# A change to a kernel

A Trainium2 kernel in raw Bass. Each change is traced through the code before it is run; then its result is given, and at the end why.

## The inputs

From the reference program:

~~~python
kernel_name = 'mk_seq_postln_d2_jaxref_r8_347a53'
~~~

The reference program's inputs, by name, type and shape:

~~~text
L0_attn_x: float32 [16, 256, 128]
L0_attn_ln1_g: float32 [128]
L0_attn_ln1_b: float32 [128]
L0_attn_w_qkv: float32 [128, 384]
L0_attn_b_qkv: float32 [384]
L0_attn_w_out: float32 [128, 128]
L0_attn_b_out: float32 [128]
L0_attn_ln2_g: float32 [128]
L0_attn_ln2_b: float32 [128]
L0_attn_w1: float32 [128, 512]
L0_attn_b1: float32 [512]
L0_attn_w2: float32 [512, 128]
L0_attn_b2: float32 [128]
L0_ffn_gate_weight: float32 [8, 128]
L0_ffn_w1: float32 [8, 512, 128]
L0_ffn_b1: float32 [8, 512]
L0_ffn_w2: float32 [8, 128, 512]
L0_ffn_b2: float32 [8, 128]
L1_attn_Wq: float32 [128, 128]
L1_attn_Wk: float32 [128, 128]
L1_attn_Wv: float32 [128, 128]
L1_attn_Wo: float32 [128, 128]
L1_attn_bo: float32 [128]
L1_ffn_gate_w: float32 [128, 8]
L1_ffn_w1: float32 [8, 128, 512]
L1_ffn_b1: float32 [8, 512]
L1_ffn_w2: float32 [8, 512, 128]
L1_ffn_b2: float32 [8, 128]
~~~

## The kernel

This version passes the check below. Parts that the changes do not touch are left out, as marked.

~~~python
import concourse.bass as bass
from concourse import mybir
from contextlib import ExitStack
P = 128
NB, TB, C = 16, 256, 128
T = NB * TB
NT = T // P
H, HD = 16, 8
BK = 64
E, F = 8, 512
FB = F // P
CT = 512
NC_ = T // CT
# ... lines 14 to 16 left out
ROW = C + 6
ROWS_OF = T
BLANKS = 9
NROWS = BLANKS * NC_ * 4 * P
BLANK = 131360.0
BLOCK = 2 * P
NBLK = (2 * T + E * (BLOCK - 1)) // BLOCK
WS = 64.0
# ... lines 25 to 37 left out
class Tally:
    def __init__(self, eng, sem, per, b):
        self.eng, self.sem, self.per, self.b, self.n = eng, sem, per, b, 0
    def inc(self, ins):
        ins.then_inc(self.sem, 1)
        self.n += 1
    def wait(self):
        self.eng.wait_ge(self.sem, self.b * self.per + self.n)
    def link(self, ins):
        self.inc(ins)
        self.wait()
class Turn:
    def __init__(self, i, off):
        self.n, self.p, self.half = i * 2 + off, off % 2, i + off // 2
        self.first = isinstance(i, int) and i * 2 + off < 1
        self.early = isinstance(i, int) and i * 2 + off < 2
def wait(eng, sem, value):
    if isinstance(value, int) and value <= 0:
        return
    eng.wait_ge(sem, value)
# ... lines 58 to 67 left out
    def sb(self, name, shape, dt=F32):
        return self.ctx.enter_context(self.nc.sbuf_tensor(f"{self.tag}__{name}", shape, dt))
    def ps(self, name, shape, dt=F32):
        return self.ctx.enter_context(self.nc.psum_tensor(f"{self.tag}__{name}", shape, dt))
    def sem(self, name):
        self.sems.append(self.nc.alloc_semaphore(f"{self.tag}__{name}"))
        return self.sems[-1]
PACKS = {
# ... lines 76 to 82 left out
    "d32": (F32, (("b1", ((E + 1) * FB,)), ("cols", (4,)), ("b2", (E,)), ("bitf", (15,)), ("bits", (45,)))),
# ... lines 84 to 103 left out
PARTS_0 = [
    [("scores", 2, 0), ("vproj", 2, 0), ("shift", 3, 1), ("lift", 1, 0), ("weights", 3, 0), ("values", 4, 3),
# ... lines 106 to 113 left out
def parts_0(step):
    for s in range(NB + STAGES_0 - 1):
        for part in PARTS_0:
            for what, stage, k in part:
                if what == "lift":
                    if s > 0:
# ... lines 120 to 126 stand in the diff
        wq, wk, wv, wo = f32["wq"], f32["wk"], f32["wv"], f32["wo"]
        cols = f32["cols"]
# ... lines 129 to 134 stand in the diff
        half = m.sb("half", [P, 2])
        rstd = m.sb("rstd", [P, 2])
        hn = m.sb("hn", [P, 2, C])
# ... lines 138 to 159 left out
        loaded = m.sem("loaded")
# ... lines 161 to 165 left out
        rstd_done = m.sem("rstd_done")
        pool_ln = m.sem("pool_ln")
        passed_pool, passed_dve = m.sem("passed_pool"), m.sem("passed_dve")
        hn_done = m.sem("hn_done")
# ... lines 170 to 196 left out
        def _(sp):
            sp.dma_start(x[:, 0:4, :], d["x"][:, 0:4, :]).then_inc(x_first, 16)
            for dst, src in ((a32[:], d["a32"]), (ident[:], d["ident"]), (a16[:], d["a16"]), (abf[:], d["abf"]),
                             (bo[:], d["b_out"].to_broadcast([P, C])), (bv[:], d["b_v"]),
                             (ks[0][:, :, 0:BK], d["kpad"]), (ks[1][:, :, 0:BK], d["kpad"]),
                             (ks[2][:, :, 0:BK], d["kpad"]),
# ... lines 203 to 208 stand in the diff
            for v in va:
                pool.memset(v[:], 0.0)
            pool.memset(hT[:, 0:BK], 0.0)
            pool.memset(mpad[:], 0.0).then_inc(cleared, 1)
            pool.wait_ge(cleared, 1)
# ... lines 214 to 219 stand in the diff
                    pool.wait_ge(var_done, n + 1)
                    settle(pool, passed_pool)
                    t = Tally(pool, pool_ln, 1, n)
                    t.link(pool.tensor_scalar(rstd[:], mv[:, :, 1], EPS, 1.0, ALU.add, ALU.mult))
                    pool.tensor_tensor(rstd[:], rstd[:], half[:], ALU.pow).then_inc(rstd_done, 1)
                if what == "norm":
                    rows_landed(pool, n)
                    for a in range(2):
                        ins = pool.tensor_tensor(keep["xs"][:, 2 * n + a, :], x[:, 2 * n + a, :], bo[:], ALU.add)
# ... lines 229 to 239 left out
        def _(act):
            act.wait_ge(loaded, 16 * LOADS)
            act.wait_ge(cleared, 4)
            def step(what, n, k):
                if what == "lift":
# ... lines 245 to 278 left out
        def _(dve):
            dve.wait_ge(loaded, 16 * LOADS)
            dve.wait_ge(cleared, 4)
            def step(what, n, k):
                if what == "stats":
                    rows_landed(dve, n)
                    wait(dve, rstd_done, n)
                    t = Tally(dve, ln, 3, n)
                    for a in range(2):
                        t.inc(dve.bn_stats(st[:, a, :], x[:, 2 * n + a, :]))
                    t.wait()
                    settle(dve, passed_dve)
                    t.inc(dve.bn_aggr(mv[:, 0, :], st[:, 0, :]))
                    dve.bn_aggr(mv[:, 1, :], st[:, 1, :]).then_inc(var_done, 1)
                if what == "norm":
                    wait(dve, lift_full, n)
                    dve.wait_ge(rstd_done, n + 1)
                    dve.tensor_scalar(hn[:, 0, :], x[:, 2 * n, :], mv[:, 0, 0:1], rstd[:, 0:1],
                                      ALU.subtract, ALU.mult)
                    dve.tensor_scalar(hn[:, 1, :], x[:, 2 * n + 1, :], mv[:, 1, 0:1], rstd[:, 1:2],
                                      ALU.subtract, ALU.mult).then_inc(hn_done, 1)
                if what == "low":
                    dve.wait_ge(high_done, n + 1)
                    for a in range(2):
                        ins = dve.scalar_tensor_tensor(out=low[:, a, :], in0=WA[:, a * TB:(a + 1) * TB],
                                                       scalar=cols[:, 2 + a:3 + a], in1=high[:, a, :],
                                                       op0=ALU.add, op1=ALU.subtract)
# ... lines 306 to 317 left out
                if what == "mpad":
# ... lines 319 to 323 left out
                    dve.tensor_tensor(mpad[:, k, :, :, 25], mx[:, k], mpad[:, k, :, :, 24],
                                      ALU.subtract).then_inc(mpad_done, 1)
                if what == "shift":
                    dve.wait_ge(mt_full, n * 2 + k + 1)
                    wait(dve, st_full, n * 8 - 4 + 4 * k)
                    dve.tensor_tensor(q2[:, k], qs[n % 2][:, :, k * P:(k + 1) * P], MT,
                                      ALU.subtract).then_inc(mt_free, 1)
                if what == "back":
# ... lines 332 to 337 left out
                    ins = dve.tensor_tensor(ob[n % 2][:, k, :].rearrange("p (a g e) -> p g a e", a=4, g=4),
                                            o4[:, :, :, 0:HD], rc4[:, :, :, None].to_broadcast([P, 4, 4, HD]),
                                            ALU.mult)
                    ins.then_inc(back_free, 1)
                if what == "output":
# ... lines 343 to 345 left out
                    x1, xs = keep["x1"][:, 2 * n:2 * n + 2, :], keep["xs"][:, 2 * n:2 * n + 2, :]
                    t.inc(dve.tensor_tensor(x1, WB[:, 0:TB].rearrange("p (t c) -> p t c", t=2), xs, ALU.add))
                    t.wait()
                    dve.tensor_tensor(xs, x1, x[:, 2 * n:2 * n + 2, :], ALU.add).then_inc(x1_done, 1)
            parts_0(step)
        @block.tensor
        def _(pe):
            pe.wait_ge(loaded, 16 * LOADS)
# ... lines 354 to 357 left out
            def step(what, n, k):
                if what == "lift":
                    wait(pe, lift_free, n)
                    wait(pe, proj_free, min(n * 4 - 1, NB * 4))
                    if n < NB:
                        pe.wait_ge(hn_done, n + 1)
                        for a in range(2):
                            ins = pe.transpose(WA[:, a * P:(a + 1) * P], hn[:, a, :], ident[:])
# ... lines 366 to 454 left out
M_JOBS = NC_
PAIRS_0 = NC_ * E
JOBS = M_JOBS + PAIRS_0
COUNT_0 = M_JOBS + 2
ROUNDS = 15
FOLD_0 = COUNT_0 + ROUNDS + 6
SPARE = 6
G_RING = 8
BEGIN, END = -4, JOBS + 3
def job(s):
    return ("m", s, 0) if s < M_JOBS else ("e", (s - M_JOBS) // E, (s - M_JOBS) % E)
def is_pair(s):
    return M_JOBS <= s < JOBS
# ... lines 468 to 475 stand in the diff
        out += [(s, s - 1)]
        if raw_pair(s) is not None:
            out += [(s, raw_pair(s))]
    return out
def places_0():
# ... lines 481 to 483 left out
    opens = {j for k, j in enumerate(order) if all(chunk(i) != chunk(j) for i in order[:k])}
    closes = {j: s for k, (s, j) in enumerate(folds_0()) if all(chunk(i) != chunk(j) for i in order[k + 1:])}
    ended = {s + 1: chunk(j) for j, s in closes.items()}
    return place, opens, set(closes), ended
def uses_0(ended):
    left, right = [], []
    for s in range(BEGIN, END):
        if 0 <= s - 1 < M_JOBS:
            left.append(("post", s - 1))
        if s in ended:
            left.append(("epost", ended[s]))
        if 0 <= s - 2 < M_JOBS:
            right.append(("turn", s - 2))
            left.append(("logits", s - 2))
        if 0 <= s + 3 < M_JOBS:
            right.append(("lift", s + 3))
        if 0 <= s - COUNT_0 <= ROUNDS + 1:
            left.append(("sum", s - COUNT_0))
        if s == COUNT_0 + ROUNDS + 2:
            left.append(("gates", 0))
    return {u: k for k, u in enumerate(left)}, {u: k for k, u in enumerate(right)}
def dense_0(nc, d, keep, gates, rows):
    with ExitStack() as ctx:
        m = Mem(nc, ctx, "d")
        d32, f32 = unpacked(m, "d32")
        b1, cols, b2, bitf = f32["b1"], f32["cols"], f32["b2"], f32["bitf"]
        bits = f32["bits"].bitcast(U32)
        xh, xl = m.sb("xh", [P, T], F16), m.sb("xl", [P, T], F16)
        w1h, w1l, w2h, w2l = (m.sb(n, [P, (E + 1) * FB * P], F16) for n in ("w1h", "w1l", "w2h", "w2l"))
        stage = m.sb("stage", [P, 2, 2, FB * P])
        hf = m.sb("hf", [P, 2, FB, CT])
# ... lines 515 to 521 stand in the diff
        st0 = m.sb("st0", [P, 4, 6])
        mv0 = m.sb("mv0", [P, 4, 2])
        rstd0 = m.sb("rstd0", [P, 4])
        st = m.sb("st", [P, 4, 6])
        mv = m.sb("mv", [P, 4, 2])
        rstd = m.sb("rstd", [P, 4])
        r = m.sb("r", [P, 4, C])
        hn = m.sb("hn", [P, 4, C])
        h2 = m.sb("h2", [P, CT])
# ... lines 531 to 538 stand in the diff
        below = m.sb("below", [P, 3, N])
        ones = m.sb("ones", [P, P])
        cnt = m.sb("cnt", [P, 3])
        neg = m.sb("neg", [P, 1])
# ... lines 543 to 548 left out
        add = m.sb("add", [P, 1], U32)
        kth = m.sb("kth", [P, 1])
        gt = m.sb("gt", [P, N])
        gT = m.sb("gT", [P, 2, P])
        HB = m.ps("HB", [P, 4, CT])
# ... lines 554 to 560 stand in the diff
        s_ = {n: m.sem(n) for n in names.split()}
        for p in range(2):
            s_["wl%d" % p] = m.sem("wl%d" % p)
        for p in range(G_RING):
            s_["g_in%d" % p] = m.sem("g_in%d" % p)
        place, opens, closes, ended = places_0()
        left, right = uses_0(ended)
        order = [j for _, j in folds_0()]
        xa, xs, x1, ident = keep["xa"], keep["xs"], keep["x1"], keep["ident"]
        def toks(c):
            return slice(c * CT, (c + 1) * CT)
# ... lines 572 to 576 left out
        def raw(s):
            i = s - M_JOBS
# ... lines 579 to 581 left out
            v = (x1 if i < NC_ else xs)[:, tiles(i % NC_), :]
            return v.rearrange("p a c -> p (a c)")
        def left_full(eng, *use):
            eng.wait_ge(s_["pb_full"], left[use] + 1)
        def right_full(eng, *use):
            eng.wait_ge(s_["qb_full"], right[use] + 1)
        block = ctx.enter_context(nc.Block())
        @block.sync
        def _(sp):
            sp.dma_start(d32[:], d["d32"]).then_inc(s_["loaded"], 16)
            for j in range(E + 1):
                wait(sp, s_["w_done"], j - 1)
# ... lines 594 to 604 stand in the diff
            sp.wait_ge(s_["sent"], 16)
            for k, j in enumerate(order):
                _, c, e = job(j)
# ... lines 608 to 617 stand in the diff
            for s in range(BEGIN, END):
                c = s + 2
                if 0 <= c < M_JOBS:
                    pool.wait_ge(s_["xh0_done"], c + 1)
                    pool.tensor_tensor(xl[:, toks(c)], h2[:], xh[:, toks(c)], ALU.subtract).then_inc(s_["xl0_done"], 1)
                if 0 <= s - 1 < M_JOBS or s in ended:
# ... lines 624 to 626 left out
                    t.link(pool.tensor_scalar(rstd[:], mv[:, :, 1], EPS, 1.0, ALU.add, ALU.mult))
                    pool.tensor_tensor(rstd[:], rstd[:], half[:], ALU.pow).then_inc(s_["rstd_done"], 1)
                    done += 1
                c = s + 4
                if 0 <= c < M_JOBS:
                    pool.wait_ge(s_["var0_done"], c + 1)
                    settle(pool, s_["passed_pool"])
                    t = Tally(pool, s_["pool0"], 1, c)
                    t.link(pool.tensor_scalar(rstd0[:], mv0[:, :, 1], EPS, 1.0, ALU.add, ALU.mult))
                    pool.tensor_tensor(rstd0[:], rstd0[:], half[:], ALU.pow).then_inc(s_["rstd0_done"], 1)
                c = s - 2
                if 0 <= c < M_JOBS:
                    pool.wait_ge(s_["xh1_done"], c + 1)
                    pool.tensor_tensor(xl[:, toks(c)], xT[:], xh[:, toks(c)], ALU.subtract).then_inc(s_["xl1_done"], 1)
        @block.scalar
        def _(act):
            act.wait_ge(s_["loaded"], 16)
            def hidden(j):
# ... lines 645 to 647 left out
                for f in range(FB):
# ... lines 649 to 651 left out
                    act.activation(hf[:, q, f], HB[:, f], gelu, scale=1.0 / WS,
# ... lines 653 to 658 left out
            def split(j):
                act.wait_ge(s_["wl%d" % (j % 2)], 32 * (j // 2 + 1))
                e = (j + E) % (E + 1)
                for a, w in enumerate((w1h, w2h)):
                    ins = act.activation(w[:, e * CT:(e + 1) * CT], stage[:, j % 2, a], ACT.Copy, scale=WS)
                ins.then_inc(s_["w_high"], 1)
            for s in range(BEGIN, END):
                c = s - 1
                if 0 <= c < M_JOBS:
                    act.wait_ge(s_["y_full"], c + 1)
                    wait(act, s_["pb_full"], left[("post", c - 2)] + 1 if c >= 2 else 0)
                    act.activation(accm[:, c % 2], YB[:, c % 2], ACT.Identity, scale=1.0 / WS,
                                   bias=cols[:, 2:3]).then_inc(s_["yf%d" % (c % 2)], 1)
                c = s + 2
                if 0 <= c < M_JOBS:
                    right_full(act, "lift", c)
                    wait(act, s_["xl0_done"], c)
                    act.activation(h2[:], QB[:], ACT.Identity, scale=cols[:, 0:1],
                                   bias=cols[:, 1:2]).then_inc(s_["qb_free"], 1)
                    act.wait_ge(s_["qb_free"], right[("lift", c)] + 1)
                    act.activation(xh[:, toks(c)], h2[:], ACT.Copy).then_inc(s_["xh0_done"], 1)
                if s == BEGIN:
# ... lines 681 to 684 left out
                if 0 <= c < M_JOBS:
                    right_full(act, "turn", c)
# ... lines 687 to 692 left out
                if 0 <= s - 4 < E:
                    split(s - 3)
        @block.vector
# ... lines 696 to 703 stand in the diff
            sums = Tally(dve, s_["fold_own"], 0, 0)
            def low(j, i):
                q, f = j % 2, slice(2 * i, 2 * i + 2)
                dve.wait_ge(s_["hi_done"], 2 * j + i + 1)
                wait(dve, s_["y_full"], j - 1)
                dve.tensor_tensor(hl[:, q, f], hf[:, q, f], hh[:, q, f], ALU.subtract).then_inc(s_["lo%d_done" % i], 1)
            def count(n):
# ... lines 711 to 713 left out
                ins.then_inc(s_["counted"], 1)
            def search(k):
                if k == 0:
                    own.wait()
                    dve.tensor_scalar(below[:, 0], L, 0.0, None, ALU.is_lt, ALU.add,
                                      accum_out=cnt[:, 0:1]).then_inc(s_["counted"], 1)
                    return
                left_full(dve, "sum", k - 1)
                if k == 1:
                    dve.tensor_scalar(neg[:], PB[:, 0:1], float(KEEP_FROM), None,
# ... lines 724 to 729 left out
                elif k <= ROUNDS + 1:
                    dve.tensor_scalar(fits[:], PB[:, 0:3], rank[:], None, ALU.is_le, ALU.add,
# ... lines 732 to 735 left out
                if k <= ROUNDS:
                    own.link(dve.tensor_tensor(cand[:], found[:].to_broadcast([P, 3]), bits[:, 3 * k - 3:3 * k],
                                               ALU.bitwise_or))
                    count(3)
                elif k == ROUNDS + 1:
                    own.link(dve.tensor_scalar(cand[:, 0:1], found[:], 1, None, ALU.bitwise_or))
                    count(1)
                else:
                    dve.tensor_scalar(add[:], PB[:, 0:1], rank[:], None, ALU.is_le).then_inc(s_["pb_free"], 1)
# ... lines 745 to 748 left out
                    dve.scalar_tensor_tensor(out=gt[:].rearrange("p (e t) -> p e t", e=E), in0=Let, scalar=kth[:],
                                             in1=Let, op0=ALU.is_ge, op1=ALU.mult).then_inc(s_["counted"], 1)
            def fold(j):
# ... lines 752 to 758 stand in the diff
                    dve.wait_ge(s_["y_full"], j + 1)
                    ins = dve.scalar_tensor_tensor(out=to, in0=YB[:, j % 2], scalar=b2s[:, e:e + 1],
                                                   in1=G[:, k % G_RING], op0=ALU.add, op1=ALU.mult)
# ... lines 762 to 764 left out
                    dve.wait_ge(s_["yf%d" % (j % 2)], j // 2 + 1)
                    dve.sem_inc(s_["g_used"], 1)
                else:
# ... lines 768 to 774 stand in the diff
                    else:
                        sums.link(ins)
            closed = 0
            for s in range(BEGIN, END):
                c = s - 3
                if 0 <= c < M_JOBS:
                    left_full(dve, "logits", c)
                    ins = dve.tensor_copy(keep["logits"][:, tiles(c), :],
                                          PB[:, 0:4 * E].rearrange("p (a e) -> p a e", a=4))
# ... lines 784 to 789 stand in the diff
                    search(s - COUNT_0)
                if s == COUNT_0 + ROUNDS + 3:
                    left_full(dve, "gates", 0)
                    dve.tensor_scalar(gT[:].rearrange("p a b -> p (a b)"), PB[:, 0:N], 1.0 / WS, None,
                                      ALU.mult).then_inc(s_["gt_done"], 1)
                    dve.sem_inc(s_["pb_free"], 1)
                if kept_raw(s - 1):
                    dve.wait_ge(s_["y_full"], s)
                    e = job(s - 1)[2]
                    dve.tensor_scalar(raw(s - 1), YB[:, (s - 1) % 2], b2s[:, e:e + 1], None,
                                      ALU.add).then_inc(s_["yf%d" % ((s - 1) % 2)], 1)
                elif is_pair(s - 1):
                    fold(s - 1)
                post = ("post", s - 1) if 0 <= s - 1 < M_JOBS else ("epost", ended[s]) if s in ended else None
# ... lines 804 to 809 stand in the diff
                    dve.wait_ge(s_["pb_free"], left[post] + 1)
                    for a in range(4):
                        norms.inc(dve.bn_stats(st[:, a, :], r[:, a, :]))
                    norms.wait()
                    settle(dve, s_["passed_dve"])
                    for a in range(4):
                        ins = dve.bn_aggr(mv[:, a, :], st[:, a, :])
# ... lines 817 to 838 stand in the diff
                        first.inc(dve.bn_stats(st0[:, a, :], x1[:, 4 * c + a, :]))
                    first.wait()
                    settle(dve, s_["passed_dve"])
# ... lines 842 to 849 stand in the diff
                        cut = slice(e * CT, (e + 1) * CT)
# ... lines 851 to 856 stand in the diff
        def _(pe):
            def split_product(dst, wh, wl, vh, vl, begin, end):
                pe.matmul(dst, wh, vh, start=begin, stop=False)
                pe.matmul(dst, wh, vl, start=False, stop=False)
                return pe.matmul(dst, wl, vh, start=False, stop=end)
            def hidden(j):
                kind, c, e = job(j)
                pe.wait_ge(s_["xl0_done" if kind == "m" else "xl1_done"], c + 1)
                pe.wait_ge(s_["w_done"], 1 if kind == "m" else e + 2)
# ... lines 866 to 882 left out
            def turned(bank, full, of):
                for a in range(4):
                    ins = pe.transpose(bank[:, a * P:(a + 1) * P], of(a), ident[:])
                ins.then_inc(s_[full], 1)
            for s in range(BEGIN, END):
# ... lines 888 to 890 left out
                if 0 <= c < M_JOBS:
                    wait(pe, s_["pb_free"], left[("post", c)])
                    pe.wait_ge(s_["yf%d" % (c % 2)], c // 2 + 1)
                    turned(PB, "pb_full", lambda a: accm[:, c % 2, a * P:(a + 1) * P])
                if s in ended:
# ... lines 896 to 902 stand in the diff
                    pe.wait_ge(s_["xn_done"], c + 1)
                    turned(QB, "qb_full", lambda a: xa[:, 4 * c + a, :])
                if 0 <= s < JOBS:
                    down(s)
                if 0 <= c < M_JOBS:
                    wait(pe, s_["pb_free"], left[("logits", c)])
                    pe.wait_ge(s_["qb_free"], right[("turn", c)] + 1)
                    for a in range(4):
                        ins = pe.matmul(PB[:, a * E:(a + 1) * E], xT[:, a * P:(a + 1) * P], keep["gate0"][:],
                                        start=True, stop=True)
                    ins.then_inc(s_["pb_full"], 1)
                c = s + 3
                if 0 <= c < M_JOBS:
                    wait(pe, s_["qb_free"], right[("lift", c)])
                    pe.wait_ge(s_["hn_done"], c + 1)
                    turned(QB, "qb_full", lambda a: hn[:, a, :])
                k = s - COUNT_0
                if 0 <= k <= ROUNDS + 1:
                    n = 3 if 0 < k <= ROUNDS else 1
                    pe.wait_ge(s_["pb_free"], left[("sum", k)])
                    pe.wait_ge(s_["counted"], k + 1)
                    pe.matmul(PB[:, 0:n], ones[:], cnt[:, 0:n], start=True, stop=True).then_inc(s_["pb_full"], 1)
                if k == ROUNDS + 2:
                    pe.wait_ge(s_["pb_free"], left[("gates", 0)])
                    pe.wait_ge(s_["counted"], k + 1)
                    for a in range(2):
                        ins = pe.transpose(PB[:, a * P:(a + 1) * P], gt[:, a * P:(a + 1) * P], ident[:])
                    ins.then_inc(s_["pb_full"], 1)
PARTS_1 = [
# ... lines 932 to 934 left out
    [("values", 3), ("linear", 3), ("keys", 1), ("queries", 1), ("lift", 0), ("copy", 3), ("join", 0), ("rank", 5),
     ("rows", 5), ("slots", 6), ("send0", 6), ("send1", 7), ("split", 1)]]
# ... lines 937 to 940 left out
def parts_1(step):
    by_step = {"lift": (0, NB - 1), "lower": (4, NB + 4), "join": (4, NB + 5)}
# ... lines 943 to 953 left out
def blocks_1(nc, m, d, keep, rows, parts, out, banks, att):
    SS, BA, BB, BC, BD = banks
    c32, f32 = unpacked(m, "c32")
    estart, before, steps, number, lane = (f32[n] for n in ("estart", "before", "steps", "number", "lane"))
    xa, base, G, ident, ident16 = keep["xa"], keep["base"], keep["G"], keep["ident"], keep["ident16"]
    w1h, w1l, w2h, w2l = (keep[n] for n in ("w1h", "w1l", "w2h", "w2l"))
    b1 = m.sb("b1", [P, E * FB])
    b2 = m.sb("b2", [P, 4 * C])
# ... lines 962 to 971 left out
    first = m.sb("first", [P, NBLK])
# ... lines 973 to 977 left out
    words = [m.sb(f"xin{p}", [P, 2, ROW]) for p in range(XIN)]
# ... lines 979 to 983 left out
    which = m.sb("which", [P, 2, 2])
# ... lines 985 to 989 left out
    NG = NT // 4
# ... lines 991 to 993 left out
    mv = [m.sb(f"mv{q}", [P, 4, 2]) for q in range(NG)]
    rstd = [m.sb(f"rstd{q}", [P, 4]) for q in range(NG)]
# ... lines 996 to 1002 left out
    names = ("loaded half_set tab_own table_done tp_full xt_done h_full gelu_done high_own lo_done y_full ys_done "
             "dest_own dest_done gt_full gt_done sum_full st_own var_done "
             "ln_own rstd_done shift_done xo_done stored passed_pool passed_dve act_out dve_out")
# ... lines 1006 to 1018 left out
    loads = [(c32[:], d["c32"]), (b1[:], d["e1_b1"]), (b2[:], d["e1_b2"])]
    def early(sp):
        for dst, src in loads:
            sp.dma_start(dst, src).then_inc(s["loaded"], 16)
    def sync(sp):
        sp.wait_ge(s["table_done"], 1)
        for b in range(NBLK):
            wait(sp, s["tp_full"], b - XIN + 1)
            wait(sp, s["dest_done"], b - XIN + 1)
            at = sp.value_load(row_at[0:1, b:b + 1], min_val=0, max_val=NROWS - BLOCK)
            if b == 0:
                for p in range(SENT):
                    sp.wait_ge(att["sent%d" % p], NB // 2 // SENT * 128)
            sp.dma_start(words[b % XIN][:], rows[ds(at, BLOCK), :].rearrange("(a p) c -> p a c", p=P)
                         ).then_inc(s["landed%d" % (b % XIN)], 16)
        fetch(sp, 0)
        for q in range(NG):
            sp.wait_ge(s["xo_done"], q + 1)
            sp.dma_start(out[:, 4 * q:4 * q + 4, :], xo[q][:]).then_inc(s["stored"], 16)
        sp.wait_ge(s["stored"], 16 * NG)
    def normal(pool, q):
# ... lines 1040 to 1042 left out
        c.link(pool.tensor_scalar(rstd[q][:], mv[q][:, :, 1], EPS, 1.0, ALU.add, ALU.mult))
        pool.tensor_tensor(rstd[q][:], rstd[q][:], half[:], ALU.pow).then_inc(s["rstd_done"], 1)
    def gpsimd(pool):
        pool.memset(half[:], -0.5).then_inc(s["half_set"], 1)
        pool.wait_ge(s["half_set"], 1)
# ... lines 1048 to 1056 left out
    def scalar(act):
        def turned(b):
            act.wait_ge(s["tp_full"], b + 1)
            wait(act, s["h_full"], 2 * b - 4)
            act.activation(xt[b % 3][:], TP[b % 2], ACT.Copy).then_inc(s["xt_done"], 1)
# ... lines 1062 to 1079 left out
        act.wait_ge(s["loaded"], 16 * len(loads))
# ... lines 1081 to 1099 left out
    def moved(dve, q):
        dve.wait_ge(s["rstd_done"], q + 1)
        dve.scalar_tensor_tensor(out=shift[q][:], in0=mv[q][:, :, 0], scalar=-1.0, in1=rstd[q][:],
                                 op0=ALU.mult, op1=ALU.mult).then_inc(s["shift_done"], 1)
    def vector(dve):
        settle(dve, s["dve_out"])
        dve.wait_ge(s["loaded"], 16 * len(loads))
# ... lines 1107 to 1144 left out
        def halves(b):
            p = b % 2
            for i in range(2):
# ... lines 1148 to 1152 left out
                dve.tensor_tensor(hl[p][:, f], hf[p][:, f], hh[p][:, f], ALU.subtract).then_inc(s["lo_done"], 1)
# ... lines 1154 to 1161 left out
        for q in range(NG):
# ... lines 1163 to 1168 left out
            for a in range(4):
                ins = dve.bn_aggr(mv[q][:, a, :], st[q % 2][:, a, :])
                ins.then_inc(s["var_done"], 1) if a == 3 else c.inc(ins)
# ... lines 1172 to 1174 left out
    def tensor(pe):
        at = {}
        def turned(b):
            pe.wait_ge(s["landed%d" % (b % XIN)], 16 * (b // XIN + 1))
            wait(pe, s["xt_done"], b - 1)
            for i in range(2):
                for a in range(2):
                    ins = pe.transpose(TP[b % 2][:, i, a * P:(a + 1) * P], xin[b % XIN][:, a, i * C:(i + 1) * C],
                                       ident16[:])
            ins.then_inc(s["tp_full"], 1)
# ... lines 1185 to 1226 left out
        pe.wait_ge(s["loaded"], 16 * len(loads))
# ... lines 1228 to 1243 left out
def attention_1(nc, d, keep, rows, parts, out, w1, w2):
    with ExitStack() as ctx:
# ... lines 1246 to 1249 left out
        same_head, before, gate1 = f32["same_head"][0:GW], f32["before"], f32["gate1"]
        ident16, identb, causal, causalT = f16["ident16"], bf16["identb"], bf16["causal"], bf16["causalT"]
        ident, xa = keep["ident"], keep["xa"]
# ... lines 1253 to 1282 left out
        mv = m.sb("mv", [P, 2, 2])
        rstd = m.sb("rstd", [P, 2])
# ... lines 1285 to 1333 left out
        def ready(eng):
            eng.wait_ge(s["loaded"], 16 * len(loads))
# ... lines 1336 to 1338 left out
        def _(sp):
            for dst, src in loads:
                sp.dma_start(dst, src).then_inc(s["loaded"], 16)
            early(sp)
            def step(what, n):
                if what == "fetch":
                    wait(sp, s["split_low"], n - 1)
# ... lines 1346 to 1351 left out
        def _(pool):
# ... lines 1353 to 1366 left out
            def step(what, n):
# ... lines 1368 to 1378 left out
                if what == "rows":
# ... lines 1380 to 1382 left out
                    pool.tensor_tensor(x[:, a:a + 2, C:2 * C], xa[:, 2 * n:2 * n + 2, :], x[:, a:a + 2, 0:C],
                                       ALU.subtract).then_inc(s["rows_done"], 1)
# ... lines 1385 to 1394 left out
                if what == "join" and n < NB + 4:
# ... lines 1396 to 1400 left out
                    pool.tensor_tensor(rstd[:], rstd[:], half[:], ALU.pow).then_inc(s["rstd_done"], 1)
# ... lines 1402 to 1411 left out
        def _(act):
            ready(act)
            def step(what, n):
# ... lines 1415 to 1449 left out
                if what == "rows":
                    act.wait_ge(s["xn_done"], n + 1)
# ... lines 1452 to 1462 left out
                if what == "split":
                    act.wait_ge(s["landed%d" % (n % 2)], 32 * (n // 2 + 1))
                    act.activation(stage[:, n % 2], stage[:, n % 2], ACT.Copy, scale=WS).then_inc(s["scaled"], 1)
# ... lines 1466 to 1475 left out
        def _(dve):
            ready(dve)
            def step(what, n):
# ... lines 1479 to 1485 left out
                if what == "features":
# ... lines 1487 to 1490 left out
                    for a, bank in enumerate((BC, BD)):
# ... lines 1492 to 1495 left out
                        dve.tensor_tensor(qd[:, a].rearrange("p (h e) -> p h e", e=HD), q,
                                          qm[:, a, :, None].to_broadcast([P, GH, HD]),
                                          ALU.subtract).then_inc(s["qd_done"], 1)
# ... lines 1499 to 1510 left out
                if what == "max":
# ... lines 1512 to 1518 left out
                    dve.tensor_tensor(mpad[:, :, :, 25], mx[:], mpad[:, :, :, 24],
                                      ALU.subtract).then_inc(s["mpad_done"], 1)
                if what == "shift":
                    dve.wait_ge(s["mt_full"], n + 1)
                    wait(dve, s["st_full"], n)
                    dve.tensor_tensor(q2[:], qs[n % 2][:].rearrange("p (k q) -> p k q", k=2), MT,
                                      ALU.subtract).then_inc(s["q2_done"], 1)
# ... lines 1526 to 1550 left out
                if what == "join":
# ... lines 1552 to 1566 left out
                    if n < NB + 4:
# ... lines 1568 to 1573 left out
                        dve.bn_aggr(mv[:, 1, :], st[:, 1, :]).then_inc(s["var_done"], 1)
                if what == "norm":
                    dve.wait_ge(s["rstd_done"], n + 1)
# ... lines 1577 to 1579 left out
                    ins.then_inc(s["xn_done"], 1)
                if what == "rank":
                    c = Tally(dve, s["lg_own"], 7, n)
                    c.link(dve.tensor_reduce(lm[:], lg[:], AX.X, ALU.max))
                    dve.tensor_tensor(ld[:], lg[:], lm[:, :, None].to_broadcast([P, 4, E]),
                                      ALU.subtract).then_inc(s["ld_done"], 1)
# ... lines 1586 to 1616 left out
                if what == "slots":
                    c = Tally(dve, s["sc_own"], 3, n)
                    c.n = 1
                    c.link(dve.tensor_tensor(sof[:], own_k[:], sc[:, None].to_broadcast([P, 2, 4, E]), ALU.mult))
# ... lines 1621 to 1626 left out
        def _(pe):
            ready(pe)
            def step(what, n):
                if what == "lift":
# ... lines 1631 to 1633 left out
                    for a in range(2):
                        ins = pe.transpose(BA[:, a * P:(a + 1) * P], xa[:, 2 * n + a, :], ident[:])
# ... lines 1636 to 1658 left out
                if what == "scores":
# ... lines 1660 to 1663 left out
                    for g in range(LH):
                        rows = slice(32 * g, 32 * g + 32)
                        pe.matmul(SS[:, g, 0:2 * P], qs[n % 2][rows, P:2 * P], ks[n % 3][rows, :],
                                  start=True, stop=False, skip_group_check=True)
                        pe.matmul(SS[:, g, 2 * P:3 * P], qs[n % 2][rows, 0:P], ks[n % 3][rows, 0:P],
# ... lines 1669 to 1680 left out
                if what == "weights":
# ... lines 1682 to 1686 left out
                    for g in range(LH):
                        rows = slice(32 * g, 32 * g + 32)
                        for i, (w, k) in enumerate(((0, 1), (1, 1), (0, 0))):
                            pe.matmul(SS[:, g, i * P:(i + 1) * P], ks[n % 3][rows, w * P:(w + 1) * P], q2[rows, k],
# ... lines 1691 to 1719 left out
                if what == "lower":
# ... lines 1721 to 1727 left out
                    if n >= 5:
                        pe.wait_ge(s["xn_done"], n - 4)
                        for a in range(2):
                            ins = pe.transpose(BA[:, TB + a * P:TB + (a + 1) * P], xa[:, 2 * (n - 5) + a, :], ident[:])
                    ins.then_inc(s["lower_full"], 1)
                if what == "join":
# ... lines 1734 to 1741 left out
                    if n >= 7 and n % 2:
# ... lines 1743 to 1746 left out
                        for a in range(4):
                            ins = pe.matmul(BB[:, at + (a + 1) * E:at + 5 * E].rearrange("p (a e) -> p a e", e=E), ones[:],
                                            chosen[:, a:a + 1].to_broadcast([P, 4 - a, E]), start=False,
# ... lines 1750 to 1757 left out
def program(nc, d, out):
    gates0 = nc.dram_tensor("gates0", [E, T], F32, kind="Internal").ap()
    rows = nc.dram_tensor("rows", [NROWS, ROW], F32, kind="Internal").ap()
    parts = nc.dram_tensor("parts", [2 * T, C], F32, kind="Internal").ap()
    with ExitStack() as ctx:
        m = Mem(nc, ctx, "keep")
        keep = {"ident": m.sb("ident", [P, P]), "gate0": m.sb("gate0", [P, E]),
                "xa": m.sb("xa", [P, NT, C]), "logits": m.sb("logits", [P, NT, E])}
# ... lines 1766 to 1772 stand in the diff
            for n in ("w1h", "w1l", "w2h", "w2l"):
                keep[n] = m2.sb(n, [P, E * FB * P], F16)
            keep["base"], keep["G"] = m2.sb("base", [P, E]), m2.sb("G", [P, NT, E])
            attention_1(nc, d, keep, rows, parts, out, d["e1_w1"], d["e1_w2"])
def heads_to_rows(w, rows, copies=(0, 1, 2)):
    import numpy as np
    lead = w.shape[:-1]
    out = np.zeros(lead + (rows, 4, 32), w.dtype)
    v = w.reshape(lead + (rows, 4, HD))
    for r in copies:
        out[..., HD * r:HD * r + HD] = v
    return out.reshape(lead + (rows, P))
# ... lines 1785 to 1830 left out
def layout(a):
# ... lines 1832 to 1856 left out
    own = {"b1": np.concatenate([per_row(a["L0_ffn_b1"]), per_row(a["L0_attn_b1"])], 1), "cols": mc,
           "b2": np.ascontiguousarray(a["L0_ffn_b2"].T), "bitf": c["bitf"], "bits": c["bits"]}
# ... lines 1859 to 1879 left out
    b2 = np.zeros((4, E, 4, C), np.float32)
    for t in range(4):
        b2[t, :, t] = a["L1_ffn_b2"]
    out["e1_b2"] = np.tile(b2.reshape(4 * E, 4 * C), (4, 1))
# ... lines 1884 to 1900 left out
~~~

## The check

Each version is built for the chip and then run in the instruction-level simulator with its race detector on. The run must end, and the outputs must be finite and agree with the reference within bounds. A version can fail by a data race, a semaphore race, a deadlock, NaN or inf, wrong values, a read of memory that it has not written, or a refusal by the build. The simulator fills memory that was never written with NaN and refuses most reads of bytes that still belong to an earlier tile. The race detector takes semaphore waits and drains, with what follows from them, as order. Queue order serves between TensorE's matmuls and transposes, except in the row-tile case below; on another engine it does not order a compute instruction's write after an earlier compute instruction's read, whatever the distance. It also counts as data races, when nothing orders them, two engines on one PSUM bank and 32-partition quadrant, reads included; two matmuls from different row tiles of one tiling mode into one bank and quadrant; and two Pool instructions in which different Q7 cores both read or both write the same 16 partitions, the cores being counted from each operand's start partition. A wait on an engine's compute instruction covers its earlier compute instructions. Most reads of SBUF or PSUM bytes last written under another tensor's name are refused, padding included.

## Change 1, to the kernel above

~~~diff
--- before.py
+++ after.py
@@ -120,7 +120,7 @@
                         step(what, s - 1, k)
                 elif 0 <= s - stage < NB:
                     step(what, s - stage, k)
-def attention_0(nc, d, keep):
+def attention_0(nc, d, keep, rows):
     with ExitStack() as ctx:
         m = Mem(nc, ctx, "a")
         (a32, f32), (a16, f16), (abf, bf16) = (unpacked(m, n) for n in ("a32", "a16", "abf"))
@@ -129,6 +129,9 @@
         spread = f16["spread"]
         ident, ident16, identb, causal = keep["ident"], f16["ident16"], bf16["identb"], bf16["causal"]
         bo = m.sb("bo", [P, P])
+        blank = m.sb("blank", [P, 4, ROW])
+        blanks = rows.rearrange("(i p r) c -> p i r c", p=P, r=4)
+        blank_set, blanked = m.sem("blank_set"), m.sem("blanked")
         x = m.sb("x", [P, NT, C])
         st = m.sb("st", [P, 2, 6])
         mv = m.sb("mv", [P, 2, 2])
@@ -203,6 +206,12 @@
                              (keep["gate0"][:], d["gate0"])):
                 sp.dma_start(dst, src).then_inc(loaded, 16)
             sp.dma_start(x[:, 4:NT, :], d["x"][:, 4:NT, :]).then_inc(x_rest, 16)
+            sp.wait_ge(blank_set, 1)
+            for i in range(BLANKS * NC_):
+                if i % 5 == 0:
+                    sp.wait_ge(hn_done, i // 5 + 1)
+                sp.dma_start(blanks[:, i], blank[:]).then_inc(blanked, 16)
+            sp.wait_ge(blanked, 16 * BLANKS * NC_)
         @block.gpsimd
         def _(pool):
             pool.memset(half[:], -0.5)
@@ -214,6 +223,7 @@
             for v in va:
                 pool.memset(v[:, :, :, HD:HD + 1], 1.0).then_inc(cleared, 1)
             pool.wait_ge(cleared, 4)
+            pool.memset(blank[:], BLANK).then_inc(blank_set, 1)
             pool.wait_ge(loaded, 16 * LOADS)
             def step(what, n, k):
                 if what == "stats":
@@ -468,8 +478,10 @@
 def kept_raw(s):
     return is_pair(s) and s + 1 < FOLD_0
 def raw_pair(s):
-    i = s - FOLD_0
-    return M_JOBS + i if i >= 0 and kept_raw(M_JOBS + i) else None
+    for j in range(M_JOBS, FOLD_0):
+        if kept_raw(j) and FOLD_0 + (j - M_JOBS) * 9 // 5 == s:
+            return j
+    return None
 def folds_0():
     out = []
     for s in range(FOLD_0, JOBS + 1):
@@ -515,7 +527,7 @@
         hh = m.sb("hh", [P, 2, FB, CT], F16)
         hl = m.sb("hl", [P, 2, FB, CT], F16)
         accm = m.sb("accm", [P, 2, CT])
-        acc = m.sb("acc", [P, 4, CT])
+        acc = m.sb("acc", [P, NC_, CT])
         tmp = m.sb("tmp", [P, CT])
         b2s = m.sb("b2s", [P, E])
         half = m.sb("half", [P, 4])
@@ -531,8 +543,6 @@
         xT = m.sb("xT", [P, CT])
         spare = m.sb("spare", [P, SPARE, CT])
         G = m.sb("G", [P, G_RING, CT])
-        blank = m.sb("blank", [P, 1, ROW])
-        blanks = rows.rearrange("(i p r) c -> p i r c", p=P, r=4)
         N = NT * E
         L = keep["logits"][:].rearrange("p a e -> p (a e)")
         Ls = m.sb("Ls", [P, N])
@@ -554,7 +564,7 @@
         YB = m.ps("YB", [P, 2, CT])
         PB = m.ps("PB", [P, CT])
         QB = m.ps("QB", [P, CT])
-        names = ("loaded half_set blank_set blanked w_high w_done var0_done rstd0_done hn_done lift_done xl0_done "
+        names = ("loaded half_set w_high w_done var0_done rstd0_done hn_done lift_done xl0_done "
                  "ln0 ln1 pool0 pool1 passed_pool passed_dve h_full h_free hi_done lo0_done lo1_done y_full yf0 yf1 macc_done "
                  "pb_full pb_free qb_full qb_free xh0_done xT_done xh1_done xl1_done var_done rstd_done xn_done "
                  "own counted raw_done gt_done sent g_used acc_done fold_own b2_done")
@@ -594,11 +604,6 @@
                 for a, n in enumerate(("w1", "w2")):
                     src = d["m_" + n] if j == 0 else d["e0_" + n][:, (j - 1) * CT:j * CT]
                     sp.dma_start(stage[:, j % 2, a], src).then_inc(s_["wl%d" % (j % 2)], 16)
-            sp.wait_ge(s_["blank_set"], 1)
-            for i in range(BLANKS * NC_):
-                if i % 4 == 0:
-                    sp.wait_ge(s_["counted"], min(i // 4 + 1, ROUNDS + 2))
-                sp.dma_start(blanks[:, i], blank[:].to_broadcast([P, 4, ROW])).then_inc(s_["blanked"], 16)
             sp.wait_ge(s_["gt_done"], 1)
             cells = gates.rearrange("e (t j) -> (e t) j", j=P).rearrange("(a p) j -> p a j", p=P)
             sp.dma_start(cells, gT[:]).then_inc(s_["sent"], 16)
@@ -608,10 +613,8 @@
                 wait(sp, s_["g_used"], k - G_RING + 1)
                 sp.dma_start(G[:, k % G_RING], gates[e:e + 1, toks(c)].to_broadcast([P, CT])
                              ).then_inc(s_["g_in%d" % (k % G_RING)], 16)
-            sp.wait_ge(s_["blanked"], 16 * BLANKS * NC_)
         @block.gpsimd
         def _(pool):
-            pool.memset(blank[:], BLANK).then_inc(s_["blank_set"], 1)
             pool.memset(half[:], -0.5).then_inc(s_["half_set"], 1)
             pool.wait_ge(s_["half_set"], 1)
             done = 0
@@ -696,8 +699,6 @@
         def _(dve):
             dve.memset(ones[:], 1.0)
             dve.memset(found[:], 0)
-            dve.wait_ge(s_["loaded"], 16)
-            dve.tensor_scalar(b2s[:], b2, WS, None, ALU.mult).then_inc(s_["b2_done"], 1)
             own = Tally(dve, s_["own"], 0, 0)
             norms = Tally(dve, s_["ln1"], 0, 0)
             first = Tally(dve, s_["ln0"], 0, 0)
@@ -752,7 +753,7 @@
                 _, c, e = job(j)
                 k = place[j]
                 dve.wait_ge(s_["g_in%d" % (k % G_RING)], 16 * (k // G_RING + 1))
-                to = acc[:, c % 4] if j in opens else tmp[:]
+                to = acc[:, c] if j in opens else tmp[:]
                 if kept_raw(j):
                     ins = dve.tensor_tensor(to, raw(j), G[:, k % G_RING], ALU.mult)
                 else:
@@ -768,7 +769,7 @@
                     ins.then_inc(s_["g_used"], 1)
                     dve.wait_ge(s_["g_used"], k + 1)
                 if j not in opens:
-                    ins = dve.tensor_tensor(acc[:, c % 4], acc[:, c % 4], tmp[:], ALU.add)
+                    ins = dve.tensor_tensor(acc[:, c], acc[:, c], tmp[:], ALU.add)
                     if j in closes:
                         ins.then_inc(s_["acc_done"], 1)
                         dve.wait_ge(s_["acc_done"], [i for i in order if i in closes].index(j) + 1)
@@ -784,6 +785,15 @@
                     ins.then_inc(s_["pb_free"], 1)
                     if c == M_JOBS - 1:
                         dve.wait_ge(s_["pb_free"], left[("logits", c)] + 1)
+                c = s + 3
+                if 0 <= c < M_JOBS:
+                    if c:
+                        right_full(dve, "lift", c - 1)
+                    dve.wait_ge(s_["rstd0_done"], c + 1)
+                    for a in range(4):
+                        ins = dve.tensor_scalar(hn[:, a, :], x1[:, 4 * c + a, :], mv0[:, a, 0:1], rstd0[:, a:a + 1],
+                                                ALU.subtract, ALU.mult)
+                        ins.then_inc(s_["hn_done"], 1) if a == 3 else first.inc(ins)
                 if 0 <= s < JOBS:
                     low(s, 1)
                 if 0 <= s - COUNT_0 <= ROUNDS + 2:
@@ -804,6 +814,7 @@
                 if post:
                     c = post[1]
                     left_full(dve, *post)
+                    wait(dve, s_["xn_done"], closed)
                     res = xs if post[0] == "post" else xa
                     dve.tensor_tensor(r[:], PB[:].rearrange("p (a c) -> p a c", a=4), res[:, tiles(c), :],
                                       ALU.add).then_inc(s_["pb_free"], 1)
@@ -817,22 +828,6 @@
                         ins.then_inc(s_["var_done"], 1) if a == 3 else norms.inc(ins)
                 if 0 <= s + 1 < JOBS:
                     low(s + 1, 0)
-                if post:
-                    closed += 1
-                    dve.wait_ge(s_["rstd_done"], closed)
-                    for a in range(4):
-                        ins = dve.tensor_scalar(xa[:, 4 * c + a, :], r[:, a, :], mv[:, a, 0:1], rstd[:, a:a + 1],
-                                                ALU.subtract, ALU.mult)
-                        ins.then_inc(s_["xn_done"], 1) if a == 3 else norms.inc(ins)
-                c = s + 3
-                if 0 <= c < M_JOBS:
-                    if c:
-                        right_full(dve, "lift", c - 1)
-                    dve.wait_ge(s_["rstd0_done"], c + 1)
-                    for a in range(4):
-                        ins = dve.tensor_scalar(hn[:, a, :], x1[:, 4 * c + a, :], mv0[:, a, 0:1], rstd0[:, a:a + 1],
-                                                ALU.subtract, ALU.mult)
-                        ins.then_inc(s_["hn_done"], 1) if a == 3 else first.inc(ins)
                 c = s + 4
                 if 0 <= c < M_JOBS:
                     for a in range(4):
@@ -842,8 +837,16 @@
                     for a in range(4):
                         ins = dve.bn_aggr(mv0[:, a, :], st0[:, a, :])
                         ins.then_inc(s_["var0_done"], 1) if a == 3 else first.inc(ins)
-                if s == BEGIN or 0 <= s - 5 < E:
-                    j = 0 if s == BEGIN else s - 4
+                if post:
+                    c = post[1]
+                    closed += 1
+                    dve.wait_ge(s_["rstd_done"], closed)
+                    for a in range(4):
+                        ins = dve.tensor_scalar(xa[:, 4 * c + a, :], r[:, a, :], mv[:, a, 0:1], rstd[:, a:a + 1],
+                                                ALU.subtract, ALU.mult)
+                        ins.then_inc(s_["xn_done"], 1) if a == 3 else norms.inc(ins)
+                if s == BEGIN + 1 or 0 <= s - 5 < E:
+                    j = 0 if s == BEGIN + 1 else s - 4
                     e = (j + E) % (E + 1)
                     dve.wait_ge(s_["w_high"], j + 1)
                     for a, (high, lo) in enumerate(((w1h, w1l), (w2h, w2l))):
@@ -851,6 +854,9 @@
                         ins = dve.scalar_tensor_tensor(out=lo[:, cut], in0=stage[:, j % 2, a], scalar=WS,
                                                        in1=high[:, cut], op0=ALU.mult, op1=ALU.subtract)
                     ins.then_inc(s_["w_done"], 1)
+                    if j == 0:
+                        dve.wait_ge(s_["loaded"], 16)
+                        dve.tensor_scalar(b2s[:], b2, WS, None, ALU.mult).then_inc(s_["b2_done"], 1)
                 if raw_pair(s) is not None:
                     fold(raw_pair(s))
         @block.tensor
@@ -896,7 +902,7 @@
                     e = ended[s]
                     pe.wait_ge(s_["pb_free"], left[("epost", e)])
                     pe.wait_ge(s_["acc_done"], sorted(ended).index(s) + 1)
-                    turned(PB, "pb_full", lambda a: acc[:, e % 4, a * P:(a + 1) * P])
+                    turned(PB, "pb_full", lambda a: acc[:, e, a * P:(a + 1) * P])
                 c = s - 2
                 if 0 <= c < M_JOBS:
                     wait(pe, s_["qb_free"], right[("turn", c)])
@@ -1766,7 +1772,7 @@
         with ExitStack() as c1:
             m1 = Mem(nc, c1, "dense")
             keep["x1"], keep["xs"] = m1.sb("x1", [P, NT, C]), m1.sb("xs", [P, NT, C])
-            attention_0(nc, d, keep)
+            attention_0(nc, d, keep, rows)
             dense_0(nc, d, keep, gates0, rows)
         with ExitStack() as c2:
             m2 = Mem(nc, c2, "routed")
~~~

### Trace

1. Hunks in order.
- `attention_0` gains `rows`.
- It also gains SBUF `blank` [P,4,ROW], the view `blanks`, and semaphores `blank_set` and `blanked`.
- Its SP issues 72 DMAs from `blank`, paced by `hn_done`.
- Its Pool does the memset of `blank`.
- `raw_pair` spreads the kept pairs by 9/5.
- `acc` grows from 4 to `NC_`=8 slots.
- Dense `blank`, `blanks`, their semaphores, DMAs and memset go.
- `b2s` moves behind the first `w_done`.
- `fold` uses `acc[:, c]`.
- The `hn` block moves ahead of `low(s, 1)`.
- The post gains `wait(dve, s_["xn_done"], closed)`.
- The `xa` normalisation moves behind `var0`.
- The first weight split moves from BEGIN to BEGIN+1.
- PE reads `acc[:, e]`.
- The call passes `rows`.

2. Blanking. NROWS = 9·8·4·128 = 36864, and 36864/512 = 72 = BLANKS·NC_, so `blanks[:, i]` is [128,4,134], equal to `blank[:]`. Writer: `pool.memset(blank[:], BLANK).then_inc(blank_set, 1)`; SP waits `blank_set` 1. Could the paced waits hang? The last is i=70, value 15; `hn_done` rises once per n and reaches 16. SP has issued every load before it waits, and the memset comes ahead of Pool's `loaded` wait, so there is no cycle. `sp.wait_ge(blanked, 16 * BLANKS * NC_)` (1152) keeps `blank` in place until all DMAs land. No printed line of dense touches `rows`.

3. Removed names. `blank_set` and `blanked` leave `names`; every printed dense use (SP twice, Pool once) goes too. SP's `counted` waits only paced the blank DMAs; `gates` is still guarded by `gt_done`, and G by `sent`.

4. `raw_pair`. Kept pairs are s=8..29, 22 of them. Targets: j=8→31, 9→32, 10→34, 15→43, 23→58, 24→59, 29→31+189//5=68. The factor 9/5 exceeds 1, so no two targets are equal, and all are at most 72. `folds_0` therefore lists 42 direct jobs (30..71) plus 22 kept, 64 in all. DVE runs `fold(s - 1)` and then `fold(raw_pair(s))`, the order in which SP loads G.

5. Could `ended = {s + 1: chunk(j)}` collide on a key? Closings: chunk 0 at 43, 1 at 58, 2 at 68 (job 29; its direct jobs 30 and 31 are folded at 31 and 32), 3 at 40, 4 at 48, 5 at 56, 6 at 64, 7 at 72. Keys are 44, 59, 69, 41, 49, 57, 65, 73: distinct and all below END=75. PE's `sorted(ended).index(s) + 1` follows the same closing order as DVE's `acc_done`.

6. Kept products now live until s=68. They sit in `spare`, `x1` and `xs` (part of the index arithmetic is left out). `x1` is last read by `hn` at s=4 and `xs` by the post at s=8; eposts use `xa`. Nothing printed overwrites them later. One slot of `acc` per chunk removes slot reuse altogether.

7. Space grows 8 KiB in dense, so a sum is needed (bytes per partition, tiny tensors rounded to 32).
- keep: 512+32+16384+1024 = 17952; `x1`, `xs` 32768: 50720.
- d32 448, xh/xl 16384, four weights 36864, stage 8192: 112608.
- hf 16384, hh/hl 16384, accm 4096, acc 16384: 165856.
- tmp 2048, b2s/half 64, statistics 320, r/hn/h2 6144: 174432.
- xT 2048, spare 12288, G 16384, Ls 1024, below 3072, ones 512: 209760.
- cnt/neg/add/kth 128, gt/gT 2048: 211936.

The Trainium skill's SBUF page gives about 208 KiB usable, 212992, so about 1056 bytes remain. Lines 543 to 548 are left out. The operands that `search` uses without a printed allocation (`rank`, `found`, `cand`, `fits`) look like columns of one to three words, which fit. This is tight but fits by what is printed. In attention, 2144 bytes are added; that total cannot be formed.

8. `hn` moved. At iteration s, c=s+3. Its inputs are `rstd0_done` c+1, produced by Pool in iteration s-1, and lift c-1, produced by PE at the end of iteration s-1. First trip s=-3, c=0: Pool at s=-4 serves it from `var0`, issued by DVE at s=-4. Middle trip s=2, c=5: PE's iteration 1 does turn(-1: none), down(1), lift(4); down(1) needs low(1,1) from DVE's iteration 1. At s=4, PE's iteration 3 has turn(1) needing `xn_done` 2, which DVE's iteration 2 posts. Pool's iteration 3 needs xl0(5) from Act's lift(5), which PE filled in its iteration 2. Every need lies in an earlier DVE iteration, so no cycle forms.

9. Same-engine hazards there. The vector page of the Trainium skill says queue order on that engine does not make a read after a write safe, so waits are required. `hn` reads `mv0` behind `rstd0_done`, whose Pool producer waited `var0_done`. Next, `bn_aggr` overwrites `mv0`: `first.wait()` sits between, and it waits for `bn_stats` issued after all four `hn` instructions, so it covers those reads. `bn_stats` rewriting `st0` comes after the `rstd0_done` wait, which covers the earlier `bn_aggr`. Pool rewrites `rstd0` only after the newer `var0_done`. `hn` itself is protected by `right_full(dve, "lift", c - 1)`.

10. `xa` normalisation moved. It reads `r`, `mv`, `rstd` after `rstd_done` reaches `closed`. Pool's order is post, then `rstd0`; DVE issues `var_done`, then `var0_done`, then waits: consistent. Does the next post overwrite `r`, `st` or `mv` too soon? `wait(dve, s_["xn_done"], closed)` stands before the write of `r`; the a==3 increment covers the three earlier reads. Pool rewrites `rstd` only after `var_done` of that later post, hence after the same wait. PE's turn(s-2) needs the chunk from iteration s-1, which still arrives. The Tally counts move with their instructions, and each waits for what has been issued.

11. Variables. `c = post[1]` is set again before the moved block, so the intervening `c = s + 4` does no harm.

12. Split. Act makes `w_high` 1 at s=-4 from `wl0`; DVE takes j=0 at s=-3 and j=1..8 at s=5..12, with no overlap and `w_done` totalling 9. PE's first hidden job waits `w_done` 1, whose DVE producer at s=-3 has no need of it. `b2s` reads `b2` after `loaded`; its first printed readers are at s=9, and earlier posts have DVE wait on its own later increments (`pb_free`, `norms`), which cover it. The moved DVE `loaded` wait precedes every printed use of d32 there. No `b2_done` wait is printed.

13. Weighing. No fault is established. The tightest place is the dense SBUF sum, about 1 KiB inside the limit with six small lines unseen. The riskiest new access is the next post's write of `r` over the deferred normalisation's reads, closed by `wait(dve, s_["xn_done"], closed)`. The forecast is a pass.

Verdict before the run: it passes the check (chance of passing: 84 in 100).

### Result

The version passed the check. It also gave the right result on a Trainium2 chip.

## Why change 1 passed

A near version failed with a semaphore race:

~~~text
SemaphoreRace: SP (I-74) waits for semaphore $101 a__blanked >= 16, which can be met by SP (I-65) (incremented it to 16) and also by SP (I-72) (incremented it to 128): on hardware the wait may pass after either.
~~~

From that version to this one:

~~~diff
--- before.py
+++ after.py
@@ -209,6 +209,6 @@
             sp.wait_ge(blank_set, 1)
             for i in range(BLANKS * NC_):
-                if i >= 8:
-                    sp.wait_ge(blanked, 16 * (i - 7))
+                if i % 5 == 0:
+                    sp.wait_ge(hn_done, i // 5 + 1)
                 sp.dma_start(blanks[:, i], blank[:]).then_inc(blanked, 16)
             sp.wait_ge(blanked, 16 * BLANKS * NC_)
@@ -815,4 +815,5 @@
                     c = post[1]
                     left_full(dve, *post)
+                    wait(dve, s_["xn_done"], closed)
                     res = xs if post[0] == "post" else xa
                     dve.tensor_tensor(r[:], PB[:].rearrange("p (a c) -> p a c", a=4), res[:, tiles(c), :],
~~~

The easiest place to break was the pacing of the 72 blanking DMAs in `attention_0`. All increment one semaphore, `blanked`, by 16, and several are in flight together.

The near version waited on that semaphore partway: `sp.wait_ge(blanked, 16 * (i - 7))`, first at i=8 for 16. Eight DMAs were then out, totalling 128. The message names this wait (I-74), met by I-65 raising the count to 16 and by I-72 raising it to 128. The value 16 therefore does not say which DMA has landed. The rule comes from the message; the Trainium skill's DMA page agrees that DMAs in flight on one semaphore can fill each other's count.

The passing version paces by another counter, `sp.wait_ge(hn_done, i // 5 + 1)`. DVE posts it once per n with `.then_inc(hn_done, 1)`, so its values rise in one order. The largest value asked is 15 and 16 are posted, so pacing cannot starve. The only remaining wait on `blanked`, `sp.wait_ge(blanked, 16 * BLANKS * NC_)`, asks for 1152, the total of all 72. No subset reaches that, so it is unambiguous and also holds `blank` until every read of it has ended.

The trace in hindsight. The forecast was right. Step 2 decided it, counting 72 DMAs, the last paced value 15 and the full total 1152. It tested the pacing only for a hang, and never asked whether a wait on `blanked` could be met by different DMAs, the risk the near version shows.

Step 3 is false in "SP twice, Pool once": dense SP used these semaphores three times, in the `blank_set` wait, the `blanked` increment and the final `blanked` wait. Step 8 is false in "Pool's iteration 3 needs xl0(5) from Act's lift(5)": Pool itself makes `xl` and posts `xl0_done`, and what it waits for from Act is `xh0_done`. Step 7's "Space grows 8 KiB in dense" is the growth of `acc` alone: the dense `blank`, 536 bytes per partition, leaves, though the sum that follows rightly omits it.

The pass settles step 7's doubt whether the dense sum, 211936 bytes of about 208 KiB, fits. Steps 6, 7 and 12 leaned on left-out lines: part of `raw`, lines 543 to 548, and the first weight split on Act.

To carry over. When a change moves a series of DMAs that share one completion semaphore, check each wait on it: every increment that the wait does not count must be ordered after the wait or after the increments that it counts. A wait for the full total issued meets this, and a partial wait with several unordered DMAs in flight does not, so there pace the issue by a different, ordered counter.
